# A change to a kernel

A Trainium2 kernel in raw Bass. Each change is traced through the code before it is run; then its result is given, and at the end why.

## The inputs

From the reference program:

~~~python
kernel_name = 'mk_flamingo_gated_d2_seqx_r8_3fdc34'
~~~

The reference program's inputs, by name, type and shape:

~~~text
x: float32 [4, 256, 256]
itok_BxS_13_99985: int32 [4, 256]
ctx_2048: float32 [4, 256, 256]
mask_BxSxS2_ff0: float32 [4, 256, 256]
g_xattn: float32 [2]
g_ffn: float32 [2]
L0_ffn_w_gate: float32 [1024, 256]
L0_ffn_w_up: float32 [1024, 256]
L0_ffn_w_down: float32 [256, 1024]
L1_xattn_wq: float32 [256, 256]
L1_xattn_bq: float32 [256]
L1_xattn_wk: float32 [256, 256]
L1_xattn_bk: float32 [256]
L1_xattn_wv: float32 [256, 256]
L1_xattn_bv: float32 [256]
L1_xattn_wo: float32 [256, 256]
L1_xattn_bo: float32 [256]
L1_ffn_positions: int32 [2, 128]
L1_ffn_ln1_w: float32 [256]
L1_ffn_ln2_w: float32 [256]
L1_ffn_q_w: float32 [3072, 256]
L1_ffn_kv_w: float32 [4160, 256]
L1_ffn_o_w: float32 [256, 2048]
L1_ffn_gate_w: float32 [16, 256]
L1_ffn_w1: float32 [16, 352, 256]
L1_ffn_w2: float32 [16, 256, 176]
L1_ffn_sh_gu_w: float32 [704, 256]
L1_ffn_sh_down_w: float32 [256, 352]
~~~

## The kernel

This version passes the check below. Parts that the changes do not touch are left out, as marked.

~~~python
import concourse.bass as bass
from concourse import mybir
from contextlib import ExitStack
P = 128
B, S, D = 4, 256, 256
T = B * S // P
TB = S // P
C = D // P
E0 = 4
VOCAB = 12500
F0 = 1024
FC = F0 // P
# ... lines 13 to 29 left out
def flamingo(nc, x, itok, ctxT, mask, gates, w_gate, w_up, w_down, wq, wkT, wvT, wo, bq, bk, bv, bo,
             ln1c, ln2c, qwT, kwT, vwT, owT, gate_wT, w_moe, ident_d, tri_d, sel_d, out):
# ... lines 32 to 34 left out
    with ctx:
# ... lines 36 to 42 left out
        armK = sb("armK", [P, 16384])
# ... lines 44 to 46 left out
        keysT = armK[:, 0:8192].bitcast(fp16).rearrange("p (b k j n) -> p b k j n", b=B, k=XH // 2, j=2)
        bkb = armK[:, 8192:8448]
        stage = armK[:, 9216:10240].bitcast(fp16).rearrange("p (w n) -> p w n", w=2)
        kstage, qstage = stage[:, 0, :], stage[:, 1, :]
        temps = armK[:, 10240:16384]
# ... lines 52 to 62 left out
        sel = armK[0:3 * E1, 14336:14336 + ROUTED * P // 2].bitcast(bf16)
        wTb = armK[0:3 * E1, 15744:15744 + T * P // 2].bitcast(bf16)
        xT2 = armK[:, 12288:14336].bitcast(fp16).rearrange("p (k c n) -> p k c n", k=2, c=C)
# ... lines 66 to 81 left out
        for n in range(PIECES):
            PLACES["k", n] = (armK, PIECE * n), (armK, PIECE * (n - 1) if n else 8192)
            PLACES["q", n] = (armK, 4096 + PIECE * n), (armK, 4096 + PIECE * (n - 1))
            PLACES["v", n] = (armR, 16896 + PIECE * n), (armR, 16896 + PIECE * (n - 1)) if n else (xw8, 0)
            PLACES["o", n] = ((armK, 9216 + PIECE * n) if n < 3 else (armR, 19968),
                              (armK, 9216 + PIECE * (n - 1) if n else 7168))
# ... lines 88 to 160 left out
        xwc = sb("xwc", [P, 4, 4])
        cc = sb("cc", [P, T, 8])
        mxC, nmC = sb("mxC", [P, 2, XH]), sb("nmC", [P, 2, XH])
        rdC = sb("rdC", [P, XH])
        mxD, nmD, rsD, riD = (sb(n, [P, 2, 2]) for n in ("mxD", "nmD", "rsD", "riD"))
        lg = sb("lg", [P, 2, 8, E1])
        lw = sb("lw", [P, 2, 3 * E1], bf16)
        wqo = hid[:, 0:4, :].rearrange("p (k c) n -> p k c n", k=2)
        diag = hid[:, 4:6, :].rearrange("p a (i n) -> p (a i) n", i=2)
        bank = [ctx.enter_context(nc.psum_tensor(f"bank{i}", [P, 512], f32)) for i in range(8)]
        def halfs(i):
            return bank[i][:, :].bitcast(bf16)
        names = ("x0 x1 tok gates ctx wkv consts raw biases wqo tri ln gw sel qw kw vw ow ow_last").split()
        ld = {n: sem("ld_" + n) for n in names}
        ld_mask = [sem(f"ld_mask{i}") for i in range(2)]
        ld_moe = [sem(f"ld_moe{i}") for i in range(len(LOADS))]
        st_out = sem("st_out")
        vec_step, pow_in, pow_out = sem("vec_step"), sem("pow_in"), sem("pow_out")
        (identb_ready, tg_ready, ones_ready, vaug_zero, kproj, keys_staged, keys_T, keysT_ready, stage_zero, keys_zero, vproj, v_ready, wabs_ready,
         wsum_ready, ternary_ready, xwb_ready, xwT_psum, xwT_ready, diag_ready, swb_psum, swb_ready) = (
            sem(n) for n in ("identb_ready tg_ready ones_ready vaug_zero kproj keys_staged keys_T keysT_ready stage_zero keys_zero vproj v_ready "
                             "wabs_ready wsum_ready ternary_ready xwb_ready xwT_psum xwT_ready diag_ready swb_psum "
                             "swb_ready").split())
        a_h, a_hTp, a_hTs, a_z, a_zsel, a_th, a_gu, a_guTp, a_guTs, a_y, a_x1 = (
            sem("a_" + n) for n in "h hTp hTs z zsel th gu guTp guTs y x1".split())
        b_xq, b_xqTp, b_xqTs, b_gu, b_th, b_p, b_q, b_qTp, b_qTs, b_d, b_x2 = (
            sem("b_" + n) for n in "xq xqTp xqTs gu th p q qTp qTs d x2".split())
        (c_xq, c_xqTp, c_xqTs, c_qp, c_q, c_qTp, c_qTs, c_s, c_sm, c_nm, c_p, c_pTp, c_pTs, c_pv, c_pvs, c_oT, c_o,
         c_oqTp, c_oqTs, c_op, c_x3) = (
            sem("c_" + n) for n in "xq xqTp xqTs qp q qTp qTs s sm nm p pTp pTs pv pvs oT o oqTp oqTs op x3".split())
        (d_h, d_xn, d_vo, d_vofree, d_qkp, d_qs, d_s, d_sm, d_nm, d_e, d_p, d_pTp, d_pTs, d_a, d_as) = (
            sem("d_" + n) for n in "h xn vo vofree qkp qs s sm nm e p pTp pTs a as".split())
        (e_x2, e_x2Tp, e_x2Ts, e_lg, e_lgs, e_ex, e_w, e_wTp, e_wTs, e_gu, e_wb, e_th, e_gud, e_act, e_dn, e_acc, e_yT,
         e_yt, e_out, e_prod, e_hi) = (
            sem("e_" + n) for n in "x2 x2Tp x2Ts lg lgs ex w wTp wTs gu wb th gud act dn acc yT yt out prod hi".split())
        w_hi, w_lo, d_xT2, d_qh, d_ah, trib_ready, d_op, d_added = (sem(n) for n in "w_hi w_lo d_xT2 d_qh d_ah trib_ready d_op d_added".split())
        b_cols, b_scaled, c_qf, c_qhi, c_biased, magic_ready = (sem(n) for n in "b_cols b_scaled c_qf c_qhi c_biased magic_ready".split())
        NV = TB * (NH * HD // 512)
        VO = {}
        def vo_step(i, late):
            b, h = divmod(i, NH)
            if late:
                at = {7: ("X", 0), 8: ("X", 1), 9: ("G", 0), 10: ("G", 1), 15: ("W", 1)}
                return [(at[h][0], b - 1, at[h][1])] if b >= 1 and h in at else []
            if i == 0:
                return [(kind, 0, u) for kind in "TV" for u in range(TB)]
            todo = [("V", c, u) for c in range(B) for u in range(NV) if i == NH * c + 2 * u - 2]
            if b + 1 < B and h in (11, 13):
                todo.append(("T", b + 1, (h - 11) // 2))
            if b >= 1 and h == 15:
                todo.append(("W", b - 1, 0))
            return todo
        def vo_plan():
            order = [key for i in range(STEPS) for late in (False, True) for key in vo_step(i, late)] + LATE
            for n, key in enumerate(order):
                VO[key] = n
            return order
        STEPS = B * NH + 5
        LATE_AT = {at + u: (kind, B - 1, u) for kind, at in (("X", 2), ("G", 4), ("W", 11)) for u in range(TB)}
        LATE = list(LATE_AT.values())
        LATE_END = max(LATE_AT) + 1
        VO_ORDER = vo_plan()
        VO_END = len(VO_ORDER)
        XT2 = {key[:2]: 1 + n for n, key in enumerate([key for key in VO_ORDER if key[0] in "TX"])}
        def weights_bank(n):
            return 4 + n % 2 if n > LATE_END else 4
        def vo_bank(key):
            return 5 if key in LATE else 6
        MISC = {}
        READER = {"Th": a_hTs, "Tg": a_guTs, "TxB": b_xqTs, "TqB": b_qTs, "Dn": b_x2, "TxC": c_xqTs, "qp": c_q,
                  "TqC": c_qTs, "To": c_o, "Toq": c_oqTs, "op": c_x3}
        def misc_plan():
            uses = [("Th", 0)]
            for i in range(FRONT):
                for kind, t in (("TxB", i - 1), ("TqB", i - 2), ("Tg", i), ("To", i - 5), ("Dn", i - 2), ("Toq", i - 5),
                                ("Th", i + 1), ("op", i - 5), ("TxC", i - 2), ("qp", i - 2), ("TqC", i - 2)):
                    if 0 <= t < T:
                        uses.append((kind, t))
            for n, use in enumerate(uses):
                MISC[use] = n
# ... lines 241 to 246 stand in the diff
                KV[i, k] = item
        def misc_bank(kind, t):
            return 2 + MISC[kind, t] % 2
        block = ctx.enter_context(nc.Block())
        @block.sync
        def _(sp):
            sp.dma_start(xs[:, 0:2, :], x[:, 0:2, :]).then_inc(ld["x0"], 16)
            sp.dma_start(ctxT_sb[:, :, :], ctxT).then_inc(ld["ctx"], 16)
            sp.dma_start(xw[:, 0, :, :], wkT).then_inc(ld["wkv"], 16)
            sp.dma_start(xw[:, 1, :, :], wvT).then_inc(ld["wkv"], 16)
            for k, w in enumerate((w_gate, w_up, w_down)):
                sp.dma_start(wraw[:, k, :], w).then_inc(ld["raw"], 16)
            sp.dma_start(xs[:, 2:T, :], x[:, 2:T, :]).then_inc(ld["x1"], 16)
            sp.dma_start(tri[:, :], tri_d).then_inc(ld["tri"], 16)
            for i in range(2):
                sp.dma_start(maskt[:, i, :], mask[i]).then_inc(ld_mask[i], 16)
            for t in range(2, T):
                sp.wait_ge(c_sm, XH * (t - 1))
                sp.dma_start(maskt[:, t % 2, :], mask[t]).then_inc(ld_mask[t % 2], 16)
            sp.wait_ge(c_s, T * T // 2)
            sp.dma_start(armK[:, 0:4096], kwT).then_inc(ld["kw"], 16)
            sp.wait_ge(c_s, T * T)
            sp.dma_start(armK[:, 4096:8192], qwT).then_inc(ld["qw"], 16)
            sp.wait_ge(c_pv, XG * T)
            sp.dma_start(armR[:, 16896:20992], vwT).then_inc(ld["vw"], 16)
            sp.wait_ge(c_x3, T)
            sp.dma_start(armK[:, 9216:12288], owT[:, 0:3 * PIECE]).then_inc(ld["ow"], 16)
            sp.dma_start(sel, sel_d).then_inc(ld["sel"], 16)
            for k, (lo, hi) in enumerate(LOADS):
                if k == 1:
                    sp.wait_ge(w_lo, SPLIT["v", PIECES - 1] + 1)
                    sp.dma_start(raw_piece("o", PIECES - 1), owT[:, 3 * PIECE:4 * PIECE]).then_inc(ld["ow_last"], 16)
                    sp.wait_ge(w_lo, SPLIT["o", PIECES - 1] + 1)
                    sp.wait_ge(d_vo, VO["V", B - 1, NV - 1] + 1)
                if k == 2:
                    sp.wait_ge(d_a, B * NH)
                sp.dma_start(armR[:, place[lo]:place[lo] + WCH * (hi - lo)],
                             w_moe[:, WCH * lo:WCH * hi]).then_inc(ld_moe[k], 16)
            for t in range(T):
                sp.wait_ge(e_out, t + 1)
                sp.dma_start(out[:, t, :], xs[:, t, :]).then_inc(st_out, 16)
            sp.wait_ge(st_out, 16 * T)
        @block.gpsimd
        def _(pool):
            nc.gpsimd.memset(magic[:, :], MAGIC).then_inc(magic_ready, 1)
            nc.gpsimd.memset(nhalf[:, :], -0.5).then_inc(ones_ready, 1)
            nc.gpsimd.memset(ones[:, :], 1.0).then_inc(ones_ready, 1)
            pool.wait_ge(ones_ready, 2)
            nc.gpsimd.memset(armK[:, 9216:10240], 0.0).then_inc(stage_zero, 1)
            for k in range(JOBS):
                pool.wait_ge(pow_in, k + 1)
                nc.gpsimd.tensor_tensor(rstd[:, k:k + 1], powin[:, k:k + 1], nhalf[:, :], ALU.pow).then_inc(pow_out, 1)
                if k in BIAS_AT:
                    t = BIAS_AT[k]
                    pool.wait_ge(swb_ready, 4)
                    pool.wait_ge(c_xq, t + 1)
                    nc.gpsimd.tensor_tensor(xs[:, t, :], xs[:, t, :], bob[:, :], ALU.add).then_inc(c_biased, 1)
                if k == 1:
                    nc.gpsimd.memset(vaug[:, :, :, :], 0.0).then_inc(vaug_zero, 1)
                    nc.gpsimd.memset(armK[:, 0:8192], 0.0).then_inc(keys_zero, 1)
                    pool.wait_ge(vaug_zero, 1)
                    for j in range(XG):
                        v = vaug.rearrange("p t (g j) a -> p t g j a", j=XG)[:, :, :, j, XG * XD + j:XG * XD + j + 1]
                        nc.gpsimd.memset(v, 1.0).then_inc(vaug_zero, 1)
        @block.vector
        def _(dve):
            steps = [0]
            def run(ins):
                steps[0] += 1
                ins.then_inc(vec_step, 1)
            def settle():
                dve.wait_ge(vec_step, steps[0])
            def step(ins):
                run(ins)
                settle()
            V = nc.vector
            def ln_stats(job, src, eps):
                job = JOB[job]
                step(V.bn_stats(st[:, :], src))
                step(V.bn_aggr(mv[:, job, :], st[:, :]))
                V.tensor_scalar(powin[:, job:job + 1], mv[:, job, 1:2], eps, None, ALU.add).then_inc(pow_in, 1)
            def ln_norm(job, src, dst):
                job = JOB[job]
                dve.wait_ge(pow_out, job + 1)
                return V.tensor_scalar(dst, src, mv[:, job, 0:1], rstd[:, job:job + 1], ALU.subtract, ALU.mult)
            dve.wait_ge(ld["consts"], 16)
            V.tensor_copy(identb[:, :], ident[:, :]).then_inc(identb_ready, 1)
            V.tensor_copy(identh[:, :], ident[:, :]).then_inc(identb_ready, 1)
            dve.wait_ge(ld["x0"], 16)
            ln_stats(("A", 0), xs[:, 0, :], 1e-5)
            ln_stats(("A", 1), xs[:, 1, :], 1e-5)
            dve.wait_ge(ld["tok"], 16)
            step(V.tensor_copy(tok[:, :], tok_i[:, :]))
            for e in range(1, E0):
                run(V.tensor_scalar(ge[:, e - 1, :], tok[:, :], float(e * (VOCAB // E0)), None, ALU.is_ge))
            settle()
            run(V.tensor_scalar(em[:, 0, :], ge[:, 0, :], -1.0, 1.0, ALU.mult, ALU.add))
            run(V.tensor_tensor(em[:, 1, :], ge[:, 0, :], ge[:, 1, :], ALU.subtract))
            run(V.tensor_tensor(em[:, 2, :], ge[:, 1, :], ge[:, 2, :], ALU.subtract))
            run(V.tensor_copy(em[:, 3, :], ge[:, 2, :]))
            settle()
            dve.wait_ge(tg_ready, 1)
            step(V.tensor_scalar(ey[:, :, :], em[:, :, :], tg[:, 0:1], 0.5, ALU.mult, ALU.mult))
            ln_norm(("A", 0), xs[:, 0, :], hbuf[:, 0, :]).then_inc(a_h, 1)
# ... lines 351 to 355 left out
            def keys(t):
                if t == 0:
                    dve.wait_ge(ld["biases"], 64)
# ... lines 359 to 364 left out
            def values(t):
                if t == 0:
                    dve.wait_ge(vaug_zero, 1 + XG)
                    dve.wait_ge(ld["biases"], 64)
# ... lines 369 to 374 left out
            def int8_weights():
                dve.wait_ge(ld["wqo"], 32)
# ... lines 377 to 484 left out
            def c_query(t):
                dve.wait_ge(c_qp, t + 1)
                dve.wait_ge(c_xq, t + 1)
                h = hbuf[:, 2, :]
                step(V.scalar_tensor_tensor(h, bank[misc_bank("qp", t)][:, 0:D], cc[:, t, 1:2],
                                            swb[:, 0:2, :].rearrange("p a n -> p (a n)"), ALU.mult, ALU.mult))
                V.tensor_tensor(h, h, bqb[:, :], ALU.add).then_inc(c_qf, 1)
            def c_query_lo(t):
                dve.wait_ge(c_qhi, t + 1)
                rows = hbuf[:, 2, :].rearrange("p (h d) -> p h d", d=XD)
                s = qstage.rearrange("p (h k d) -> p h k d", h=XH, d=XD)
                V.tensor_tensor(s[:, :, 2, :], rows, s[:, :, 0, :], ALU.subtract).then_inc(c_q, 1)
            def c_scores(t, k):
# ... lines 498 to 501 left out
                dve.wait_ge(c_s, T * t + k + 1)
# ... lines 503 to 547 left out
            def vo_read(key):
                kind, b, u = key
                n = VO[key]
                p = vo_bank(key)
                t = TB * b + u
                if kind != "W":
                    dve.wait_ge(d_vo, n + 1)
                if kind in "TX":
                    if n == 0:
                        dve.wait_ge(ld["ln"], 32)
                    w = ln1_sb if kind == "T" else ln2_sb
                    run(V.tensor_scalar(ctxT_sb[:, 0, P * t:P * t + P], bank[p][:, 0:P], w[:, 0:1], None, ALU.mult))
                    V.tensor_scalar(ctxT_sb[:, 1, P * t:P * t + P], bank[p][:, P:2 * P], w[:, 1:2], None,
                                    ALU.mult).then_inc(d_vofree, 1)
                    dve.wait_ge(d_vofree, n + 1)
                    full, hi, lo = (a[:, :, P * t:P * t + P] for a in (ctxT_sb, xT2[:, 0], xT2[:, 1]))
                    step(V.tensor_scalar(hi, full, XSCALE, None, ALU.mult))
                    V.scalar_tensor_tensor(lo, full, XSCALE, hi, ALU.mult, ALU.subtract).then_inc(d_xT2, 1)
                elif kind == "V":
                    q, l = divmod(u, TB)
                    V.tensor_scalar(vals[:, b % 2, l, 512 * q:512 * q + 512], bank[p][:, :], 1 / (XSCALE * WSCALE),
                                    None, ALU.mult).then_inc(d_vofree, 1)
                elif kind == "G":
                    L = lg[:, u, :, :]
                    step(V.tensor_reduce(L[:, 0, 8:9], bank[p][:, 0:E1], AX.X, ALU.max, negate=True))
                    V.tensor_scalar(L[:, 1, :], bank[p][:, 0:E1], L[:, 0, 8:9], None, ALU.add).then_inc(d_vofree, 1)
                else:
                    dve.wait_ge(e_w, t + 1)
                    dve.wait_ge(ld["sel"], 16)
                    dve.wait_ge(d_vo, n + 1)
                    V.tensor_copy(wTb[:, P * t:P * t + P], halfs(p)[0:3 * E1, 0:P]).then_inc(d_vofree, 1)
            def split_lo(kind, n):
                w = split_piece(kind, n)
                dve.wait_ge(w_hi, SPLIT[kind, n] + 1)
                V.scalar_tensor_tensor(w[:, 1, :], raw_piece(kind, n), WSCALE, w[:, 0, :], ALU.mult,
                                       ALU.subtract).then_inc(w_lo, 1)
            int8_weights()
            for i in range(FRONT):
                a, g, m, s, o = (0 <= i - n < T for n in (0, 1, 2, 3, 5))
                if a:
                    zsel(i)
                if s:
                    c_scores(i - 3, 0)
                if (i, 0) in KV:
                    (keys if KV[i, 0][0] == "K" else values)(KV[i, 0][1])
                if a:
                    a_gated(i)
                if g:
                    b_hidden(i - 1, 0)
                if s:
                    c_scores(i - 3, 1)
                if (i, 1) in KV:
                    (keys if KV[i, 1][0] == "K" else values)(KV[i, 1][1])
                if o:
                    c_out(i - 5)
                if i == FRONT - 1:
                    for u in range(TB):
                        vo_read(("T", 0, u))
                if m:
                    b_back(i - 2)
                    c_stats(i - 2)
                if s:
                    c_scores(i - 3, 2)
                if (i, 2) in KV:
                    (keys if KV[i, 2][0] == "K" else values)(KV[i, 2][1])
                if m:
                    c_front(i - 2)
                if i + 1 < T:
                    a_norm(i + 1)
                if i == 0:
                    ternary_scales()
                    ternary(0)
                    ternary(1)
                if a:
                    x1(i)
                    b_stats(i)
                if s:
                    c_scores(i - 3, 3)
                if (i, 3) in KV:
                    (keys if KV[i, 3][0] == "K" else values)(KV[i, 3][1])
                if o:
# ... lines 629 to 644 stand in the diff
                    (keys if KV[i, 5][0] == "K" else values)(KV[i, 5][1])
                if g:
                    b_quant(i - 1)
                if s:
                    c_scores(i - 3, 6)
                if g:
                    b_round(i - 1)
                if i == 0:
                    dve.wait_ge(ld["x1"], 16)
                if i == 1:
                    ternary(2)
                    int8_scales()
                if i + 2 < T:
# ... lines 658 to 666 stand in the diff
                            stage(u)
                if i == FRONT - 1:
                    split_lo("q", 0)
            def d_softmax(g):
                r = g % 2
                dve.wait_ge(d_s, g + 1)
                run(V.tensor_reduce(mxD[:, r, 0:1], bank[2 + r][:, 0:P], AX.X, ALU.max))
                step(V.tensor_reduce(mxD[:, r, 1:2], bank[2 + r][:, P:3 * P], AX.X, ALU.max))
                V.tensor_scalar(nmD[:, r, :], mxD[:, r, :], -SCALE / QSCALE ** 2, None, ALU.mult).then_inc(d_nm, 1)
            def d_normalise(g):
                r = g % 2
                dve.wait_ge(d_e, 2 * g + 2)
                step(V.reciprocal(riD[:, r, :], rsD[:, r, :]))
                run(V.tensor_scalar(probD[:, r, 0:P], probD[:, r, 0:P], riD[:, r, 0:1], None, ALU.mult))
                V.tensor_scalar(probD[:, r, P:3 * P], probD[:, r, P:3 * P], riD[:, r, 1:2], None,
                                ALU.mult).then_inc(d_p, 1)
            def d_qk_lo(g):
                dve.wait_ge(d_qh, g + 1)
                V.scalar_tensor_tensor(qk[:, g % 2, 1, :], bank[g % 2][:, :], QSCALE / (XSCALE * WSCALE),
                                       qk[:, g % 2, 0, :], ALU.mult, ALU.subtract).then_inc(d_qs, 1)
            def d_attn_lo(g):
                dve.wait_ge(d_ah, g + 1)
                V.scalar_tensor_tensor(attnT[:, g % 2, 1, :], bank[5][:, 0:S], QSCALE, attnT[:, g % 2, 0, :],
                                       ALU.mult, ALU.subtract).then_inc(d_as, 1)
            def d_add(b):
                dve.wait_ge(d_op, NH * (b + 1))
                for u in range(TB):
                    ins = V.scalar_tensor_tensor(hid[:, TB * b + u, :], bank[7][:, D * u:D * u + D],
                                                 1 / (QSCALE * WSCALE), hid[:, TB * b + u, :], ALU.mult, ALU.add)
                    run(ins) if u < TB - 1 else ins.then_inc(d_added, 1)
                dve.wait_ge(d_added, b + 1)
            def e_square(t):
                j = JOB["E", t]
                if t >= TB:
                    dve.wait_ge(d_vo, VO["X", t // TB - 1, t % TB] + 1)
                step(V.tensor_tensor_reduce(out=x2buf[:, t % TB, :], in0=hid[:, t, :], in1=hid[:, t, :], scale=1.0 / D,
                                            scalar=0.0, op0=ALU.mult, op1=ALU.add, accum_out=mv[:, j, 1:2]))
                V.tensor_scalar(powin[:, j:j + 1], mv[:, j, 1:2], 1e-6, None, ALU.add).then_inc(pow_in, 1)
            def e_scale(t):
                j = JOB["E", t]
                dve.wait_ge(pow_out, j + 1)
                V.tensor_scalar(x2buf[:, t % TB, :], hid[:, t, :], rstd[:, j:j + 1], None, ALU.mult).then_inc(e_x2, 1)
            def e_route(t):
                r = t % 2
                L = lg[:, r, :, :]
                mx8, pr, keep, w, r1, r2 = (L[:, i, :] for i in range(6))
                dve.wait_ge(e_ex, t + 1)
                step(V.tensor_reduce(mx8[:, 9:10], pr, AX.X, ALU.add))
                step(V.reciprocal(mx8[:, 10:11], mx8[:, 9:10]))
                step(V.tensor_scalar(pr, pr, mx8[:, 10:11], None, ALU.mult))
                step(V.max(mx8[:, 0:8], pr))
                step(V.memset(mx8[:, TOPK:8], 2.0))
                step(V.match_replace(out=keep, in_to_replace=mx8[:, 0:8], in_values=pr, imm_value=-1.0))
                step(V.tensor_scalar(keep, keep, 0.0, None, ALU.is_lt))
            def e_weights(t):
                r = t % 2
                L = lg[:, r, :, :]
                mx8, pr, keep, w, r1, r2 = (L[:, i, :] for i in range(6))
                step(V.tensor_tensor(w, keep, pr, ALU.mult))
                step(V.tensor_reduce(mx8[:, 9:10], w, AX.X, ALU.add))
                step(V.reciprocal(mx8[:, 10:11], mx8[:, 9:10]))
                step(V.tensor_scalar(w, w, mx8[:, 10:11], None, ALU.mult))
                if t >= 2:
                    dve.wait_ge(d_vo, VO["W", t // TB - 1, r] + 1)
                step(V.tensor_copy(lw[:, r, 0:E1], w))
                step(V.tensor_tensor(r1, w, lw[:, r, 0:E1], ALU.subtract))
                step(V.tensor_copy(lw[:, r, E1:2 * E1], r1))
                step(V.tensor_tensor(r2, r1, lw[:, r, E1:2 * E1], ALU.subtract))
                V.tensor_copy(lw[:, r, 2 * E1:3 * E1], r2).then_inc(e_w, 1)
            dve.wait_ge(ld["tri"], 16)
            V.tensor_copy(trib[:, :], tri[:, :]).then_inc(trib_ready, 1)
            G = B * NH
            for i in range(STEPS):
                b, h = divmod(i, NH)
                if 4 <= i < G + 4:
                    d_attn_lo(i - 4)
                if i == 0:
                    d_qk_lo(0)
                    split_lo("v", 0)
                    split_lo("v", 1)
# ... lines 747 to 757 left out
                if i in SPLIT_AT:
                    split_lo(*SPLIT_AT[i])
# ... lines 760 to 769 left out
            for n in range(2 * CH):
# ... lines 771 to 783 left out
                if EARLY <= n + AHEAD < CH:
                    split_lo("moe", n + AHEAD)
# ... lines 786 to 801 left out
        def _(act):
            A = nc.scalar
            for dst, src, n in ((ident[:, :], ident_d, "consts"),
# ... lines 805 to 809 left out
                act.dma_start(dst, src).then_inc(ld[n], 16)
            act.wait_ge(ld["gates"], 16)
# ... lines 812 to 863 left out
            def c_qT(t):
                act.wait_ge(c_qTp, t + 1)
                if t >= 2:
                    act.wait_ge(c_s, T * (t - 1))
                copy(qTC[:, t % 2, :, :], bank[misc_bank("TqC", t)][:, :].bitcast(fp16), c_qTs)
            def c_exp(t, g):
                act.wait_ge(c_nm, XG * t + g + 1)
                for h in range(XG * g, XG * g + XG):
                    sc = scores[:, t % 2, h, :]
                    ins = A.activation(sc, sc, ACT.Exp, bias=nmC[:, t % 2, h:h + 1])
                ins.then_inc(c_p, 1)
# ... lines 875 to 881 left out
                if t >= 1:
                    act.wait_ge(c_oT, t)
                copy(oT_sb[:, :, :], bank[6][0:XA, :], c_pvs)
            def c_oqT(t):
                act.wait_ge(c_oqTp, t + 1)
                if t >= 1:
                    act.wait_ge(c_op, t)
                copy(oqT[:, :, :], halfs(misc_bank("Toq", t))[:, 0:D], c_oqTs)
            def keys(t):
                act.wait_ge(keys_T, t + 1)
                b, l = divmod(t, TB)
                act.wait_ge(keys_zero, 1)
                for j in range(2):
                    rows = slice(64 * j, 64 * j + 64)
                    copy(keysT[rows, b, :, j, P * l:P * l + P],
                         bank[5][rows, :].bitcast(fp16).rearrange("p (k n) -> p k n", k=XH // 2), keysT_ready)
            def magnitudes():
                act.wait_ge(ld["raw"], 48)
                for k in range(3):
                    if k:
                        act.wait_ge(wabs_ready, k)
                    A.activation(armR[:, 6144:8192], wraw[:, k, :], ACT.Abs,
                                 accum_out=wsum[:, k:k + 1]).then_inc(wabs_ready, 1)
            def split_hi(kind, n):
                for k, (lo, hi) in enumerate(LOADS):
                    if (kind, n) == ("moe", lo):
                        act.wait_ge(ld_moe[k], 16)
                if kind in "kqv" and n == 0:
                    act.wait_ge(ld[kind + "w"], 16)
                if kind == "o":
                    act.wait_ge(ld["ow_last" if n == PIECES - 1 else "ow"], 16)
                if (kind, n) == ("k", 0):
                    act.wait_ge(keys_staged, T)
                if (kind, n) == ("v", 0):
                    act.wait_ge(c_op, T)
                if (kind, n) == ("moe", 0):
                    act.wait_ge(d_vo, VO["V", B - 1, TB - 1] + 1)
                if SPLIT[kind, n]:
                    act.wait_ge(w_lo, SPLIT[kind, n])
                A.activation(split_piece(kind, n)[:, 0, :], raw_piece(kind, n), ACT.Copy,
                             scale=WSCALE).then_inc(w_hi, 1)
            a_hT(0)
            for i in range(FRONT):
                a, g, m, s, r, o = (0 <= i - n < T for n in range(6))
                if g:
                    b_xT(i - 1)
                if a:
                    a_tanh(i)
                if i == 0:
                    magnitudes()
                if r:
                    c_pT(i - 4, 0)
                if g:
                    b_tanh(i - 1, 0)
                if KV.get((i, 0), "V")[0] == "K":
                    keys(KV[i, 0][1])
                if m:
                    b_qT(i - 2)
                if r:
                    c_pT(i - 4, 1)
                if a:
                    a_guT(i)
                if KV.get((i, 1), "V")[0] == "K":
                    keys(KV[i, 1][1])
                if r:
                    c_pT(i - 4, 2)
                if s:
                    c_exp(i - 3, 0)
                if o:
                    c_oqT(i - 5)
                if r:
                    c_pT(i - 4, 3)
                if i + 1 < T:
                    a_hT(i + 1)
                if KV.get((i, 2), "V")[0] == "K":
                    keys(KV[i, 2][1])
                if i == 1:
                    act.wait_ge(xwT_psum, 1)
                    copy(xwT.rearrange("p k c n -> p (k c n)"), halfs(4)[:, 0:1024], xwT_ready)
                if m:
# ... lines 962 to 973 stand in the diff
                    c_exp(i - 3, 2)
                if m:
                    c_qT(i - 2)
                if r:
                    c_pT(i - 4, 6)
                if g:
                    if i == 1:
                        act.wait_ge(magic_ready, 1)
                    b_scale(i - 1)
                if r:
                    c_pT(i - 4, 7)
# ... lines 985 to 993 stand in the diff
                for u in range(TB):
                    act.wait_ge(d_vofree, VO["G", b, u] + 1)
                    A.activation(lg[:, u, 1, :], lg[:, u, 1, :], ACT.Exp).then_inc(e_ex, 1)
            G = B * NH
            act.wait_ge(ternary_ready, 3)
            for i in range(STEPS):
                b, h = divmod(i, NH)
                if 4 <= i < G + 4:
                    g = i - 4
                    act.wait_ge(d_a, g + 1)
                    if g >= 2:
                        act.wait_ge(d_op, g - 1)
                    A.activation(attnT[:, g % 2, 0, :], bank[5][:, 0:S], ACT.Copy, scale=QSCALE).then_inc(d_ah, 1)
                if h == 11 and b >= 1:
                    route_exp(b - 1)
                if i < G:
                    act.wait_ge(d_qkp, i + 1)
                    if i >= 2:
                        act.wait_ge(d_s, i - 1)
                    A.activation(qk[:, i % 2, 0, :], bank[i % 2][:, :], ACT.Copy,
                                 scale=QSCALE / (XSCALE * WSCALE)).then_inc(d_qh, 1)
                if i == 0:
                    split_hi("v", 0)
                    split_hi("v", 1)
                if 2 <= i < G + 2:
                    g = i - 2
                    act.wait_ge(d_pTp, g + 1)
                    if g >= 2:
                        act.wait_ge(d_a, g - 1)
                    copy(probDT[:, g % 2, :], bank[4][:, 0:3 * P], d_pTs)
                if 1 <= i < G + 1:
                    g = i - 1
                    r = g % 2
                    act.wait_ge(d_nm, g + 1)
                    if g >= 2:
                        act.wait_ge(d_pTp, g - 1)
                    A.activation(probD[:, r, 0:P], bank[2 + r][:, 0:P], ACT.Exp, bias=nmD[:, r, 0:1],
                                 scale=SCALE / QSCALE ** 2, accum_out=rsD[:, r, 0:1]).then_inc(d_e, 1)
                    A.activation(probD[:, r, P:3 * P], bank[2 + r][:, P:3 * P], ACT.Exp, bias=nmD[:, r, 1:2],
                                 scale=SCALE / QSCALE ** 2, accum_out=rsD[:, r, 1:2]).then_inc(d_e, 1)
                if i in SPLIT_AT:
                    split_hi(*SPLIT_AT[i])
            for n in range(2 * CH):
                half, c = divmod(n, CH)
                r, rows = n % 2, P if c < CH - 1 else LAST
                act.wait_ge(e_gu, n + 1)
                if n >= 2:
                    act.wait_ge(e_act, n - 1)
                A.activation(thE[0:rows, r, :], bank[2 * r][0:rows, :], ACT.Tanh,
                             scale=0.5 / (WSCALE * XSCALE)).then_inc(e_th, 1)
                if EARLY <= n + AHEAD < CH:
                    split_hi("moe", n + AHEAD)
                if n == 6:
                    route_exp(B - 1)
                if c < ROUTED:
                    act.wait_ge(e_prod, half * ROUTED + c + 1)
                else:
                    act.wait_ge(e_gud, n + 1)
                if n >= 2:
                    act.wait_ge(e_dn, n - 1)
                copy(actE[0:rows, r, 0, :], thE[0:rows, r, :], e_hi)
                if c == CH - 1:
                    act.wait_ge(e_dn, n + 1)
                    for k in range(C):
                        copy(ctxT_sb[:, k, 512 * half:512 * half + 512], bank[6 + k][:, :], e_yT)
        @block.tensor
        def _(pe):
            M = nc.tensor.matmul
            Tr = nc.tensor.transpose
            def key_value(item):
                n = list(KV.values()).index(item)
                if n == 0:
                    pe.wait_ge(ld["wkv"], 32)
                else:
                    before, tile = list(KV.values())[n - 1]
                    if before == "K":
                        pe.wait_ge(keys_staged, tile + 1)
                    else:
                        pe.wait_ge(v_ready, XG * (tile + 1))
                kind, t = item
# ... lines 1074 to 1167 left out
            def c_score(t, k):
# ... lines 1169 to 1174 left out
                M(bank[SB[k % 2]][:, :], qTC[:, t % 2, k, :], keysT[:, t // TB, k, :, :],
                  start=True, stop=True).then_inc(c_s, 1)
# ... lines 1177 to 1213 left out
            def vo_make(key):
# ... lines 1215 to 1227 left out
                elif kind == "G":
                    pe.wait_ge(d_vofree, VO["X", b, u] + 1)
                    pe.wait_ge(ld["gw"], 16)
# ... lines 1231 to 1266 left out
            pe.wait_ge(ld["ctx"], 16)
            for i in range(FRONT):
# ... lines 1269 to 1310 left out
                if i == FRONT - 1:
# ... lines 1312 to 1340 left out
                if i == FRONT - 1:
# ... lines 1342 to 1420 left out
            for n in range(2 * CH):
# ... lines 1422 to 1427 left out
                if n == 0:
                    pe.wait_ge(ld["sel"], 16)
# ... lines 1430 to 1461 left out
def kernel(**inputs):
# ... lines 1463 to 1492 left out
    arrays = {
# ... lines 1494 to 1512 left out
        "kwT": pieces(kv[:NH * HD]),
# ... lines 1514 to 1529 left out
~~~

## The check

Each version is built for the chip and then run in the instruction-level simulator with its race detector on. The run must end, and the outputs must be finite and agree with the reference within bounds. A version can fail by a data race, a semaphore race, a deadlock, NaN or inf, wrong values, a read of memory that it has not written, or a refusal by the build. The simulator fills memory that was never written with NaN and refuses most reads of bytes that still belong to an earlier tile. The race detector takes semaphore waits and drains, with what follows from them, as order. Queue order serves between TensorE's matmuls and transposes, except in the row-tile case below; on another engine it does not order a compute instruction's write after an earlier compute instruction's read, whatever the distance. It also counts as data races, when nothing orders them, two engines on one PSUM bank and 32-partition quadrant, reads included; two matmuls from different row tiles of one tiling mode into one bank and quadrant; and two Pool instructions in which different Q7 cores both read or both write the same 16 partitions, the cores being counted from each operand's start partition. A wait on an engine's compute instruction covers its earlier compute instructions. Most reads of SBUF or PSUM bytes last written under another tensor's name are refused, padding included.

## Change 1, to the kernel above

~~~diff
--- before.py
+++ after.py
@@ -241,6 +241,7 @@
             return uses
         FRONT = T + 5
         MISC_USES = misc_plan()
+        KEY_SPLITS = range(FRONT - 6, FRONT - 2)
         KV = {}
         for i, tiles in ((1, range(0, 3)), (2, range(3, 6)), (3, range(6, 8))):
             for k, item in enumerate([("K", t) for t in tiles] + [("V", t) for t in tiles]):
@@ -629,16 +630,16 @@
                     c_back(i - 5)
                 if g:
                     b_hidden(i - 1, 1)
+                if m:
+                    c_query(i - 2)
                 if s:
                     c_scores(i - 3, 4)
                 if (i, 4) in KV:
                     (keys if KV[i, 4][0] == "K" else values)(KV[i, 4][1])
                 if m:
-                    c_query(i - 2)
+                    c_query_lo(i - 2)
                 if a:
                     b_front(i)
-                if m:
-                    c_query_lo(i - 2)
                 if s:
                     c_scores(i - 3, 5)
                 if (i, 5) in KV:
@@ -658,9 +659,8 @@
                     ln_stats(("A", i + 2), xs[:, i + 2, :], 1e-5)
                 if s:
                     c_scores(i - 3, 7)
-                if i in (FRONT - 4, FRONT - 3):
-                    split_lo("k", 2 * (i - FRONT + 4))
-                    split_lo("k", 2 * (i - FRONT + 4) + 1)
+                if i in KEY_SPLITS:
+                    split_lo("k", KEY_SPLITS.index(i))
                 if i == FRONT - 3:
                     for stage in (d_stats, d_square, d_scale):
                         for u in range(TB):
@@ -962,12 +962,12 @@
                     c_xT(i - 2)
                 if g:
                     b_tanh(i - 1, 1)
-                if s:
-                    c_exp(i - 3, 1)
                 if r:
                     c_pT(i - 4, 4)
                 if m:
                     c_query_hi(i - 2)
+                if s:
+                    c_exp(i - 3, 1)
                 if r:
                     c_pT(i - 4, 5)
                 if s:
@@ -985,9 +985,8 @@
                     c_oT_(i - 4)
                 if s:
                     c_exp(i - 3, 3)
-                if i in (FRONT - 4, FRONT - 3):
-                    split_hi("k", 2 * (i - FRONT + 4))
-                    split_hi("k", 2 * (i - FRONT + 4) + 1)
+                if i in KEY_SPLITS:
+                    split_hi("k", KEY_SPLITS.index(i))
                 if i == FRONT - 1:
                     split_hi("q", 0)
             def route_exp(b):
~~~

### Trace

1. The hunks in order.
 - Builder: adds `KEY_SPLITS = range(FRONT - 6, FRONT - 2)`.
 - Vector: `c_query(i - 2)` moves ahead of `c_scores(i - 3, 4)`; `c_query_lo(i - 2)` moves ahead of `b_front(i)`. These touch `hbuf[:, 2, :]`, `qstage`, a misc bank, `c_qf`, `c_qhi`, `c_q`.
 - Vector: `split_lo("k", n)` goes from two per trip to one per trip (`armK`, `w_hi`, `w_lo`).
 - Scalar: `c_exp(i - 3, 1)` moves behind `c_pT(i - 4, 4)` and `c_query_hi(i - 2)`.
 - Scalar: `split_hi("k", n)` is spread the same way.

2. Constants. T = 4·256/128 = 8, TB = 2, FRONT = 13. `KEY_SPLITS` is 7, 8, 9, 10. The old trips were 9 (pieces 0, 1) and 10 (pieces 2, 3). Pieces 0 to 3 are still all made, in the same order on both engines, so the `SPLIT` numbering is kept. Piece 0 moves two trips earlier, piece 1 one trip earlier.
 `keysT` holds 8192 fp32 columns = 16384 fp16 per partition. Over b = 4 that is 4096 each, with n = 256, so XH = 16. `c_exp` covers heads `XG * g` to `XG * g + XG`, and XG = 4 fits.

3. The moved `c_query`. It waits `c_qp` t+1 and `c_xq` t+1. Could the qp product need a later Vector step? In `misc_plan`, the use two places before qp is op of tile i-5, or an earlier kind when that is absent. Its reader semaphore is `c_x3`. `c_back(i - 5)` stands before `b_hidden(i - 1, 1)`, still ahead of the new place. Whether TensorE issues qp before its sixth score product is in left-out lines, so this point stays open.

4. The moved `c_query_lo` and `c_exp`. `c_query_lo` waits `c_qhi`. Scalar reaches `c_query_hi` after `c_xT`, `b_tanh(i - 1, 1)` and `c_pT(i - 4, 4)`. Now `c_exp(i - 3, 1)` no longer precedes it, which removes a wait on `c_nm` there. `c_query_hi` in turn needs `c_qf`, incremented by the earlier `c_query`. The subtraction still has its `c_qhi` wait before reading `hbuf` and `qstage`. No cycle shows in the printed lines; the bodies of `c_query_hi` and `c_pT` are left out.

5. Piece k0: are its bytes free by trip 7? `kwT` lands in `armK[:, 0:4096]`, which is `keysT` for b = 0 and 1, read by tiles 0 to 3. The load waits `c_s` ≥ `T * T // 2` = 32. `c_scores` waits `T * t + k + 1`, so tile 3 ends at 32, in trip 6 (t = i - 3). The memory itself is free. The destination for n = 0 is at column 8192, over `bkb`, and `split_hi` waits `keys_staged` ≥ T = 8; key tiles are finished in trip 3. That closes the overlay question.

6. Can the load be issued by trip 7, though? The sync queue carries more before it:
 `for t in range(2, T): sp.wait_ge(c_sm, XH * (t - 1))` and then `mask[t]`.
 - t = 2: waits 16, tile 0 masked.
 - t = 5: waits 64, tile 3 masked.
 - t = 6: waits 80, tile 4 masked.
 - t = 7: waits 96, tile 5 masked.
 Only then come `sp.wait_ge(c_s, 32)` and the `kwT` DMA. So `ld["kw"]` needs `c_sm` ≥ 96, a stronger condition than `c_s` ≥ 32.

7. When does `c_sm` reach 96? The increment itself is left out, but its count releases `maskt[:, t % 2, :]` from tile t - 2. XH per tile over six tiles is 96, and tile 5's scores are handled by `c_scores(5, k)`, called on Vector in trip i = 8. At the end of trip 7, `c_scores(4, 7)` has run and the count stands at 5·16 = 80. The sync queue has passed t = 6 and is held at t = 7.

8. Follow trip 7 to its end. Vector calls `split_lo("k", 0)`, which does `dve.wait_ge(w_hi, SPLIT[kind, n] + 1)`, that is 1. Scalar calls `split_hi("k", 0)` in trip 7: `if kind in "kqv" and n == 0: act.wait_ge(ld[kind + "w"], 16)`. `ld["kw"]` is incremented only by the DMA behind the 96 wait. Vector cannot enter trip 8 to do `c_scores(5, ...)`, because it waits for `w_hi`.
 The cycle is: Vector trip 8 → `w_hi` → `ld["kw"]` → sync queue at `c_sm` 96 → Vector trip 8. Even if another engine raised `c_sm`, tile 5's masking would still follow Vector's trip 8.

9. Contrast with the old trip 9. Vector had run `c_scores(5, 7)` in trip 8 and `c_scores(6, 7)` in trip 9, count 112 ≥ 96, so the load could go. This confirms that the 96 threshold fits the passing code and that moving piece 0 to trip 7 crosses it. Pieces 1 to 3 at trips 8 to 10 would meet the threshold, but they come behind piece 0.

10. Weighing. The ring in step 8 closes on every schedule, since all three queues are held by explicit waits. The unseen TensorE order in step 3 is only a possible further cycle of the same kind. No unordered access shows up before trip 7 in the printed lines. The forecast is a hang: Vector and Scalar stop at the end of trip 7, with the sync queue waiting for `c_sm` 96.

Verdict before the run: it deadlocks (chance of passing: 4 in 100).

### Result

The version deadlocked.

~~~text
DeadlockException: Deadlock detected!
simulate(): machine quiescent with 8 timeline(s) still parked — deadlock:
  Core 0: DVE waits for ACT, ACT waits for SP, SP waits for DVE.
  Core 0: DVE is stuck at I-1381 (TensorScalarPtr, kernel.py:583): w_hi (Sem229) is 0 and must be >= 1. ACT I-4286 (Activation, kernel.py:921) would add 1, but comes 1 instruction after I-4285, where ACT is stuck; 40 more instructions would add to it.
  Core 0: ACT is stuck at I-4285 (EventSemaphore, just before kernel.py:921): ld_kw (Sem115) is 0 and must be >= 16. SP I-76 (DMACopy, kernel.py:268) would add 16, but comes 1 instruction after I-74, where SP is stuck.
  Core 0: SP is stuck at I-74 (DMACopy, kernel.py:266): c_sm (Sem180) is 80 and must be >= 96. DVE I-11760 (ISA, kernel.py:506) would add 1, but comes 3 instructions after I-1381, where DVE is stuck; 47 more instructions would add to it.
  Core 0: PL is stuck at I-187 (TensorTensor, kernel.py:299): pow_in (Sem127) is 22 and must be >= 23. DVE I-1420 (TensorScalarPtr, kernel.py:328) would add 1, but comes 26 instructions after I-1381, where DVE is stuck; 25 more instructions would add to it.
  Core 0: PE is stuck at I-6928 (EventSemaphore, just before kernel.py:1137): b_xqTs (Sem163) is 7 and must be >= 8. ACT I-4289 (TensorCopy, kernel.py:814) would add 1, but comes 3 instructions after I-4285, where ACT is stuck.
~~~

## Trying a fix

Steps 6 to 8 found this ring. DVE holds at `w_hi` 0 for 1, ACT at `ld_kw` 0 for 16, SP at `c_sm` 80 for 96. A repair must start piece 0 after `c_scores(5, 7)`, so trip 8; shifting `KEY_SPLITS` moves both engines together.

~~~diff
--- before.py
+++ after.py
@@ -242,5 +242,5 @@
         FRONT = T + 5
         MISC_USES = misc_plan()
-        KEY_SPLITS = range(FRONT - 6, FRONT - 2)
+        KEY_SPLITS = range(FRONT - 5, FRONT - 1)
         KV = {}
         for i, tiles in ((1, range(0, 3)), (2, range(3, 6)), (3, range(6, 8))):
~~~

Pieces 0 to 3 now fall in trips 8 to 11. In trip 8 Vector finishes tile 5's scores before `split_lo`, so `c_sm` likely reaches 96 and the `kwT` load can go. Piece 3 ends in trip 11, ahead of `split_hi("q", 0)` in trip 12, so the numbering holds. New risks are a left-out reader of columns 8192 to 9216 in trip 9, or a TensorE wait on the key pieces; both look small. Chance of passing: 86 in 100.

The patched version passed the check.

The run confirms that one shift moves both engines past the ring; it was not run on a chip. The patch cures the fault. It gives up part of the advance: only piece 0 now comes earlier than before the change, and piece 3 moves from trip 10 to trip 11. "A repair must start piece 0 after `c_scores(5, 7)`" is false: issuing the `kwT` load before the t = 7 mask wait would also open the ring.

## Why change 1 failed

The deciding rule comes from the code and the message: a queue blocked at a wait issues nothing behind it, so a DMA inherits every wait ahead of it on its queue. Before the change, the position of `split_lo("k", 0)` in trip 9, behind `c_scores(5, 7)`, protected these lines. A chip would likely hang too (not run), as the Trainium skill's page "Debugging Trainium Hangs" lists unsatisfiable semaphore waits as a cause.

The trace in hindsight. The forecast of a hang was right, and by the real cause. Steps 6 to 8 decided it, and they hold; step 9's count for the old order recounts correctly. Step 7 placed the `c_sm` increment in `c_scores`, whose body is partly left out; the message confirms that it is a DVE increment. Steps 3 and 4 rested on left-out TensorE and Scalar lines. The patched version keeps the moved `c_query`, `c_query_lo` and `c_exp`, so in the simulator those moves cause no deadlock or race with the key pieces in trips 8 to 11; on a chip this is not run.

To carry over. When the first use of a loaded buffer moves to an earlier loop trip, check every wait ahead of that DMA on its issuing queue, not only the wait that guards its bytes, and compare each count with what the blocked engine has produced by that trip.
